# A change to a kernel

A Trainium2 kernel in Tile for eight cores. Each change is traced through the code before it is run; then its result is given, and at the end why.

## The inputs

From the reference program:

~~~python
kernel_name = 'mk_macaron_d2_jaxref_r8_c91a48'
~~~

The reference program's inputs, by name, type and shape, before any split over the cores:

~~~text
L0_attn_x: bfloat16 [2, 1024, 256]
L0_attn_w_qkv: bfloat16 [6144, 256]
L0_attn_w_out: bfloat16 [256, 2048]
L0_ffn_w_gate_up: bfloat16 [2048, 256]
L0_ffn_w_proj: bfloat16 [256, 1024]
L1_attn_W_Q: bfloat16 [256, 256]
L1_attn_W_K: bfloat16 [256, 256]
L1_attn_W_V: bfloat16 [256, 256]
L1_ffn_gate_w: bfloat16 [8, 256]
L1_ffn_gate_b: bfloat16 [8]
L1_ffn_W1: bfloat16 [8, 128, 256]
L1_ffn_W2: bfloat16 [8, 256, 128]
L1_ffn_W3: bfloat16 [8, 128, 256]
L1_ffn_Ws1: bfloat16 [128, 256]
L1_ffn_Ws2: bfloat16 [256, 128]
L1_ffn_Ws3: bfloat16 [128, 256]
~~~

## The kernel

This version passes the check below.

~~~python
import numpy as np
import ml_dtypes
from concourse import mybir, bass
BF = mybir.dt.bfloat16
HF = mybir.dt.float16
F32 = mybir.dt.float32
ACT = mybir.ActivationFunctionType
ALU = mybir.AluOpType
AX = mybir.AxisListType
GROUPS = [list(range(8))]
EPS_LN = 1e-5
EPS_RMS = float(np.finfo(np.float32).eps)
RZ_LO = 1e-30
RZ_HI = 1e25
SCALE = 1.0 / float(np.sqrt(128.0))
def input_shard_spec():
    eight = ("core_a", "core_b", "hbm")
    return {
        "L0_attn_x": ("core_a", ("core_b", "hbm"), None),
        "L0_ffn_w_gate_up": (eight, None),
        "L0_ffn_w_proj": (None, eight),
        "L0_attn_w_out": (None, eight),
        "L1_ffn_W1": (eight, None, None),
        "L1_ffn_W2": (eight, None, None),
        "L1_ffn_W3": (eight, None, None),
    }
def _bf(a):
    return np.ascontiguousarray(np.asarray(a, np.float32)).astype(ml_dtypes.bfloat16)
def _hf(a):
    return np.ascontiguousarray(np.asarray(a, np.float32)).astype(np.float16)
def _rope_tables():
    inv = 1.0 / 10000.0 ** (np.arange(0, 128, 2, dtype=np.float64) / 128)
    f = inv[:, None] * np.arange(1024, dtype=np.float64)[None, :]
    cos = np.concatenate([np.cos(f), np.cos(f)], 0)
    sin = np.concatenate([-np.sin(f), np.sin(f)], 0)
    return _hf(np.stack([cos, sin], 1))
def _xpos_tables():
    j = np.arange(128, dtype=np.float64)
    sv = (2 * j + 0.4 * 256) / (1.4 * 256)
    inv = 1.0 / 10000.0 ** (j / 128)
    n = np.arange(1024, dtype=np.float64)
    ang = inv[:, None] * n[None, :]
    lg = np.log(sv)[:, None] * (n / 64.0)[None, :] + np.log(0.96875) * n[None, :]
    qs, ks = np.exp(lg), np.exp(-lg)
    t = np.stack([np.cos(ang) * qs, np.sin(ang) * qs, np.cos(ang) * ks, np.sin(ang) * ks], 1)
    t = t.reshape(128, 4, 4, 256)
    return _bf(np.stack([t[:, :, r % 4, :] for r in range(8)], 0))
def _small_tables():
    w = np.zeros((8, 128, 4), np.float32)
    for r in range(8):
        for j in range(4):
            w[r, :, j] = 1.0 if j < r % 4 else 0.0
    return w
def kernel(tc, ins, outs):
    nc = tc.nc
    x_in = ins["L0_attn_x"]
    out = outs[0]
    rope_d = nc.inline_tensor(_rope_tables(), name="rope_tab")
    xpos_d = nc.inline_tensor(_xpos_tables(), name="xpos_tab")
    small_d = nc.inline_tensor(_small_tables(), name="small_tab")
    ident_d = nc.inline_tensor(_bf(np.eye(128)), name="ident_tab")
    identh_d = nc.inline_tensor(_hf(np.eye(128)), name="identh_tab")
    causal_d = nc.inline_tensor(_bf(np.triu(np.ones((128, 128)))), name="causal_tab")
    from contextlib import ExitStack
    with ExitStack() as es:
        P = es.enter_context(tc.sbuf_pool(name="persist", bufs=1))
        W = es.enter_context(tc.sbuf_pool(name="work", bufs=2))
        PS = es.enter_context(tc.psum_pool(name="ps", bufs=2))
        def pt(shape, dt, name):
            return P.tile(shape, dt, name=name)
        def ps_s():
            return PS.tile([128, 2, 512], F32, name="ps_s", tag="s", bufs=2)
        def ps_o():
            return PS.tile([128, 512], F32, name="ps_o", tag="o", bufs=2)
        def ps_m():
            return PS.tile([128, 512], F32, name="ps_m", tag="m", bufs=2)
        def ps_t(dt=BF):
            return PS.tile([128, 1024], dt, name="ps_t", tag="m", bufs=2)
        pid_sp = nc.sync.partition_id()
        pid_pe = nc.tensor.partition_id()
        x = pt([128, 2, 256], F32, "x")
        xb = pt([128, 2, 256], BF, "xb")
        nc.sync.dma_start(out=xb[:], in_=x_in[0].rearrange("(t p) d -> p t d", p=128))
        wgu = pt([128, 2, 256], BF, "wgu")
        nc.scalar.dma_start(out=wgu[:], in_=ins["L0_ffn_w_gate_up"][:, :].rearrange("(t p) d -> p t d", p=128))
        wpr = pt([128, 2, 128], BF, "wpr")
        nc.scalar.dma_start(out=wpr[:], in_=ins["L0_ffn_w_proj"][:, :].rearrange("(t p) h -> p t h", p=128))
        identh = pt([128, 128], HF, "identh")
        nc.sync.dma_start(out=identh[:], in_=identh_d[:, :])
        ident = pt([128, 128], BF, "ident")
        nc.sync.dma_start(out=ident[:], in_=ident_d[:, :])
        wqkv = pt([128, 3, 2, 256], BF, "wqkv")
        wq_r = ins["L0_attn_w_qkv"][:, :].rearrange("(s r t p) d -> s r p t d", s=3, r=8, p=128)
        for s_ in range(3):
            nc.sync.dma_start(out=wqkv[:, s_], in_=wq_r[s_, bass.ds(pid_sp, 1)].squeeze(0))
        wo = pt([128, 2, 256], BF, "wo")
        nc.scalar.dma_start(out=wo[:], in_=ins["L0_attn_w_out"][:, :].rearrange("(t p) h -> p t h", p=128))
        w13 = pt([128, 2, 256], BF, "w13")
        nc.scalar.dma_start(out=w13[:, 0, :], in_=ins["L1_ffn_W1"][0])
        nc.scalar.dma_start(out=w13[:, 1, :], in_=ins["L1_ffn_W3"][0])
        w2 = pt([128, 2, 128], BF, "w2")
        nc.scalar.dma_start(out=w2[:], in_=ins["L1_ffn_W2"][0].rearrange("(t p) i -> p t i", p=128))
        rope = pt([128, 2, 1024], HF, "rope")
        nc.sync.dma_start(out=rope[:], in_=rope_d[:, :, :])
        ws13 = pt([128, 2, 256], BF, "ws13")
        nc.sync.dma_start(out=ws13[:, 0, :], in_=ins["L1_ffn_Ws1"][:, :])
        nc.sync.dma_start(out=ws13[:, 1, :], in_=ins["L1_ffn_Ws3"][:, :])
        ws2 = pt([128, 2, 128], BF, "ws2")
        nc.sync.dma_start(out=ws2[:], in_=ins["L1_ffn_Ws2"][:, :].rearrange("(t p) i -> p t i", p=128))
        gw = pt([8, 256], BF, "gw")
        nc.sync.dma_start(out=gw[:], in_=ins["L1_ffn_gate_w"][:, :])
        gbb = pt([128, 8], BF, "gbb")
        nc.sync.dma_start(out=gbb[:], in_=ins["L1_ffn_gate_b"][:].unsqueeze(0).to_broadcast([128, 8]))
        wr = pt([128, 3, 2, 256], BF, "wr")
        for i, n in enumerate(("L1_attn_W_Q", "L1_attn_W_K", "L1_attn_W_V")):
            nc.sync.dma_start(out=wr[:, i], in_=ins[n][:, :].rearrange("(t p) o -> p t o", p=128))
        xpos = pt([128, 4, 256], BF, "xpos")
        nc.sync.dma_start(out=xpos[:], in_=xpos_d[bass.ds(pid_sp, 1)].squeeze(0))
        wm = pt([128, 4], F32, "wm")
        nc.sync.dma_start(out=wm[:], in_=small_d[bass.ds(pid_sp, 1)].squeeze(0))
        causal = pt([128, 128], BF, "causal")
        nc.sync.dma_start(out=causal[:], in_=causal_d[:, :])
        onesb = pt([128, 1], BF, "onesb")
        nc.vector.memset(onesb[:], 1.0)
        onesf = pt([128, 1], F32, "onesf")
        nc.vector.memset(onesf[:], 1.0)
        mhalf = pt([128, 2], F32, "mhalf")
        nc.gpsimd.memset(mhalf[:], -0.5)
        def quant(w, groups, n):
            wg = w.rearrange("p (g k) -> p g k", k=64)
            s = pt([128, groups], F32, f"qs{n}")
            nc.vector.tensor_reduce(out=s[:], in_=wg, axis=AX.X, op=ALU.add, apply_absolute_value=True)
            sb = pt([128, groups], BF, f"qsb{n}")
            nc.vector.tensor_scalar(out=sb[:], in0=s[:], scalar1=1.0 / 64, scalar2=1e-8, op0=ALU.mult, op1=ALU.max)
            th = pt([128, 2, groups], F32, f"qth{n}")
            k = 0.5 + 2.0 ** -9
            nc.vector.tensor_scalar(out=th[:, 0], in0=sb[:], scalar1=k, scalar2=None, op0=ALU.mult)
            nc.vector.tensor_scalar(out=th[:, 1], in0=sb[:], scalar1=-k, scalar2=None, op0=ALU.mult)
            a = pt([128, groups, 64], BF, f"qa{n}")
            b = pt([128, groups, 64], BF, f"qb{n}")
            shp = [128, groups, 64]
            nc.vector.tensor_tensor(out=a[:], in0=wg, in1=th[:, 0].unsqueeze(2).to_broadcast(shp), op=ALU.is_gt)
            nc.vector.tensor_tensor(out=b[:], in0=wg, in1=th[:, 1].unsqueeze(2).to_broadcast(shp), op=ALU.is_lt)
            nc.vector.tensor_tensor(out=a[:], in0=a[:], in1=b[:], op=ALU.subtract)
            nc.vector.tensor_tensor(out=b[:], in0=a[:], in1=sb[:].unsqueeze(2).to_broadcast(shp), op=ALU.mult)
            nc.vector.tensor_tensor(out=b[:], in0=b[:], in1=wg, op=ALU.subtract)
            nc.vector.tensor_tensor(out=b[:], in0=b[:], in1=wg, op=ALU.add)
            return b
        def transposes(blocks, dst, engine="v"):
            p = ps_t()
            for i, blk in enumerate(blocks):
                nc.tensor.transpose(p[:, i * 128:(i + 1) * 128], blk, ident[:])
            src = p[:, : 128 * len(blocks)]
            if engine == "v":
                nc.vector.tensor_copy(dst, src)
            else:
                nc.scalar.copy(dst, src)
        def exchange(dst, src, **kw):
            with tc.collective(replica_groups=GROUPS, shared_outs=[dst], sems=1) as cc:
                inc = cc.remote_dma_broadcast_einops(dst, src, remote_sem=cc.sems[0], **kw)
                cc.wait_inc(cc.sems[0], inc, acquire=[dst])
        AG = dict(repeat="R p f -> S p R f")
        A2A = dict(rearrange="R p (S f) -> S p R f")
        q_gu = quant(wgu[:].rearrange("p t d -> p (t d)"), 8, "gu")
        gu_m = pt([128, 512], BF, "gu_m")
        qg = q_gu[:].rearrange("p g k -> p (g k)")
        transposes([qg[:, t * 256 + dk * 128: t * 256 + dk * 128 + 128] for dk in range(2) for t in range(2)], gu_m[:], "s")
        guT = pt([128, 8, 512], BF, "guT")
        exchange(guT[:], gu_m[:], **AG)
        q_pr = quant(wpr[:].rearrange("p t h -> p (t h)"), 4, "pr")
        pr_m = pt([128, 256], BF, "pr_m")
        qp = q_pr[:].rearrange("p g k -> p (g k)")
        transposes([qp[:, t * 128:(t + 1) * 128] for t in range(2)], pr_m[:], "s")
        prT = pt([128, 8, 256], BF, "prT")
        exchange(prT[:], pr_m[:], **AG)
        def layernorm_T(dst, n):
            for t in range(2):
                st = W.tile([128, 6], F32, name="ln_st")
                nc.vector.bn_stats(out=st[:], in_=x[:, t, :])
                mv = W.tile([128, 2], F32, name="ln_mv")
                nc.vector.bn_aggr(out=mv[:], in_=st[:])
                ve = W.tile([128, 1], F32, name="ln_ve")
                nc.vector.tensor_scalar(out=ve[:], in0=mv[:, 1:2], scalar1=EPS_LN, scalar2=None, op0=ALU.add)
                rs = W.tile([128, 1], F32, name="ln_rs")
                nc.gpsimd.tensor_tensor(out=rs[:], in0=ve[:], in1=mhalf[:, 0:1], op=ALU.pow)
                xn = W.tile([128, 256], HF, name="ln_xn")
                nc.vector.tensor_scalar(out=xn[:], in0=x[:, t, :], scalar1=mv[:, 0:1], scalar2=rs[:], op0=ALU.subtract, op1=ALU.mult)
                p = ps_t(HF)
                for dk in range(2):
                    nc.tensor.transpose(p[:, dk * 128:(dk + 1) * 128], xn[:, dk * 128:(dk + 1) * 128], identh[:])
                nc.vector.tensor_copy(dst[:, :, t * 128:(t + 1) * 128], p[:, :256].rearrange("p (k n) -> p k n", k=2))
        def ffn(n, between=None):
            xnT = W.tile([128, 2, 256], HF, name="xnT")
            layernorm_T(xnT, n)
            res = between() if between else None
            hT = W.tile([128, 8, 256], BF, name="hT", bufs=1)
            hsq = W.tile([128, 8, 256], BF, name="hsq", bufs=1)
            for j2 in range(4):
                ps = ps_s()
                for gu in range(2):
                    for jj in range(2):
                        j = 2 * j2 + jj
                        for dk in range(2):
                            slot = gu * 4 + j // 2
                            lw = guT[:, slot, dk * 256 + (j % 2) * 128: dk * 256 + (j % 2) * 128 + 128]
                            nc.tensor.matmul(ps[:, gu, jj * 256:(jj + 1) * 256], lw, xnT[:, dk, :], start=dk == 0, stop=dk == 1)
                sg = W.tile([128, 512], BF, name="sg")
                nc.scalar.activation(sg[:], ps[:, 0, :], ACT.Silu)
                hv = hT[:, 2 * j2: 2 * j2 + 2, :].rearrange("p a b -> p (a b)")
                nc.vector.tensor_tensor(out=hv, in0=ps[:, 1, :], in1=sg[:], op=ALU.mult)
                nc.scalar.activation(hsq[:, 2 * j2: 2 * j2 + 2, :].rearrange("p a b -> p (a b)"), hv, ACT.Square)
            ss = ps_m()
            y = ps_o()
            for t in range(2):
                for j in range(8):
                    nc.tensor.matmul(y[:, t * 256:(t + 1) * 256], hT[:, j, t * 128:(t + 1) * 128], prT[:, j, :], start=j == 0, stop=j == 7)
            for t in range(2):
                for j in range(8):
                    nc.tensor.matmul(ss[:, t:t + 1], hsq[:, j, t * 128:(t + 1) * 128], onesb[:], start=j == 0, stop=j == 7)
            ms = W.tile([128, 2], F32, name="ms")
            nc.vector.tensor_scalar(out=ms[:], in0=ss[:, 0:2], scalar1=4.0 / 1024, scalar2=4.0 * EPS_RMS, op0=ALU.mult, op1=ALU.add)
            ir = W.tile([128, 2], F32, name="ir")
            nc.gpsimd.tensor_tensor(out=ir[:], in0=ms[:], in1=mhalf[:], op=ALU.pow)
            for t in range(2):
                nc.vector.scalar_tensor_tensor(out=x[:, t, :], in0=y[:, t * 256:(t + 1) * 256], scalar=ir[:, t:t + 1], in1=x[:, t, :], op0=ALU.mult, op1=ALU.add)
            return res
        def prep_rest():
            ex_m = pt([128, 768], BF, "ex_m")
            transposes([w13[:, a, dk * 128:(dk + 1) * 128] for a in range(2) for dk in range(2)] + [w2[:, t, :] for t in range(2)], ex_m[:], "s")
            wo_m = pt([128, 512], BF, "wo_m")
            transposes([wo[:, t, h * 128:(h + 1) * 128] for h in range(2) for t in range(2)], wo_m[:], "s")
            sh = pt([128, 768], BF, "sh")
            transposes([ws13[:, a, dk * 128:(dk + 1) * 128] for a in range(2) for dk in range(2)] + [ws2[:, t, :] for t in range(2)], sh[:], "s")
            qkvT = pt([128, 2, 768], BF, "qkvT")
            for dk in range(2):
                transposes([wqkv[:, s, h, dk * 128:(dk + 1) * 128] for s in range(3) for h in range(2)], qkvT[:, dk, :], "v")
            gwT = pt([128, 2, 8], BF, "gwT")
            p = ps_t()
            for dk in range(2):
                nc.tensor.transpose(p[:, dk * 8:(dk + 1) * 8], gw[:, dk * 128:(dk + 1) * 128], ident[:8, :8])
            nc.vector.tensor_copy(gwT[:].rearrange("p a b -> p (a b)"), p[:, :16])
            return ex_m, wo_m, sh, qkvT, gwT
        nc.vector.tensor_copy(x[:], xb[:])
        ex_m, wo_m, sh, qkvT, gwT = prep_rest()
        exT = pt([128, 8, 768], BF, "exT")
        exchange(exT[:], ex_m[:], **AG)
        woT = pt([128, 8, 512], BF, "woT")
        exchange(woT[:], wo_m[:], **AG)
        ffn(0)
        nc.scalar.preload_act_table(ACT.Exp)
        x0 = pt([128, 2, 256], F32, "x0")
        nc.gpsimd.tensor_copy(x0[:], x[:])
        XTm = pt([128, 2, 256], HF, "XTm")
        layernorm_T(XTm, 1)
        XT = pt([128, 8, 2, 256], HF, "XT")
        exchange(XT[:].rearrange("p r k n -> p r (k n)"), XTm[:].rearrange("p k n -> p (k n)"), **AG)
        qkT = pt([128, 2, 2, 2048], HF, "qkT")
        V = pt([128, 16, 2, 129], HF, "V")
        nc.gpsimd.memset(V[:, :, :, 128:129], 1.0)
        def project_qk(h, b):
            for s in (1, 0):
                raw = W.tile([128, 1024], HF, name="raw", bufs=3)
                ps = ps_s()
                for c in range(2):
                    for dk in range(2):
                        nc.tensor.matmul(
                            ps[:, c, :], qkvT[:, dk, (s * 2 + h) * 128:(s * 2 + h) * 128 + 128],
                            XT[:, 4 * b + 2 * c: 4 * b + 2 * c + 2, dk, :], start=dk == 0, stop=dk == 1)
                nc.scalar.copy(raw[:], ps[:].rearrange("p a b -> p (a b)"))
                swp = W.tile([128, 1024], HF, name="swp", bufs=3)
                nc.sync.dma_start(out=swp[0:64, :], in_=raw[64:128, :])
                nc.sync.dma_start(out=swp[64:128, :], in_=raw[0:64, :])
                dst = qkT[:, s, h, b * 1024:(b + 1) * 1024]
                nc.vector.tensor_tensor(out=dst, in0=raw[:], in1=rope[:, 0, :], op=ALU.mult)
                nc.vector.tensor_tensor(out=swp[:], in0=swp[:], in1=rope[:, 1, :], op=ALU.mult)
                nc.vector.tensor_tensor(out=dst, in0=dst, in1=swp[:], op=ALU.add)
        def project_v(b):
            for q in range(4):
                pv = ps_o()
                for t in range(2):
                    tt = b * 8 + q * 2 + t
                    for dk in range(2):
                        nc.tensor.matmul(pv[:, t * 256:(t + 1) * 256], XT[:, tt // 2, dk, (tt % 2) * 128:(tt % 2) * 128 + 128], qkvT[:, dk, 512:768], start=dk == 0, stop=dk == 1)
                nc.vector.tensor_copy(V[:, b * 8 + q * 2: b * 8 + q * 2 + 2, :, 0:128], pv[:].rearrange("p (a h d) -> p a h d", a=2, h=2))
        OTm = {}
        OT = {}
        for h in range(2):
            for t in range(2):
                OTm[h, t] = pt([128, 1024], HF, f"OTm{h}{t}")
                OT[h, t] = pt([128, 8, 128], HF, f"OT{h}{t}")
        rzall = pt([128, 32], F32, "rzall")
        def unit(h, t, b):
            qv = qkT[:, 0, h, b * 1024:(b + 1) * 1024].rearrange("p (o u n) -> p o u n", o=4, u=2)[:, :, t, :]
            Pt = W.tile([128, 8, 512], BF, name="Pt", bufs=2)
            for j in range(4):
                ps = ps_s()
                for c in range(2):
                    kt = 2 * j + c
                    nc.tensor.matmul(ps[:, c, :], qkT[:, 1, h, b * 1024 + kt * 128: b * 1024 + kt * 128 + 128], qv, start=True, stop=True)
                nc.scalar.activation(Pt[:, 2 * j:2 * j + 2, :].rearrange("p a b -> p (a b)"), ps[:].rearrange("p a b -> p (a b)"), ACT.Exp, scale=SCALE)
            tp = ps_t(HF)
            os = W.tile([128, 4, 128], HF, name="os")
            for g in range(2):
                o = ps_o()
                for qq in range(2):
                    q = 2 * g + qq
                    for kt in range(8):
                        nc.tensor.matmul(o[:, qq * 129:(qq + 1) * 129], Pt[:, kt, q * 128:(q + 1) * 128], V[:, b * 8 + kt, h, :], start=kt == 0, stop=kt == 7)
                ov = o[:, 0:258].rearrange("p (a c) -> p a c", c=129)
                c0 = h * 16 + t * 8 + b * 4 + g * 2
                rz = rzall[:, c0:c0 + 2].unsqueeze(2)
                nc.vector.reciprocal(out=rz, in_=ov[:, :, 128:129])
                nc.vector.tensor_tensor(out=os[:, 2 * g:2 * g + 2, :], in0=ov[:, :, 0:128], in1=rz.to_broadcast([128, 2, 128]), op=ALU.mult)
                for qq in range(2):
                    q = 2 * g + qq
                    nc.tensor.transpose(tp[:, q * 128:(q + 1) * 128], os[:, q, :], identh[:])
            nc.vector.tensor_copy(OTm[h, t][:, b * 512:(b + 1) * 512], tp[:, 0:512])
        def slow_attention():
            for h in range(2):
                for t in range(2):
                    for c in range(8):
                        b = c // 4
                        q0 = c * 256 + t * 128
                        ps = ps_s()
                        for k in range(2):
                            nc.tensor.matmul(ps[:, k, :], qkT[:, 0, h, q0:q0 + 128], qkT[:, 1, h, b * 1024 + k * 512: b * 1024 + k * 512 + 512], start=True, stop=True)
                        pv = ps[:].rearrange("p a b -> p (a b)")
                        mx = W.tile([128, 2], F32, name="sl_mx")
                        nc.vector.tensor_reduce(out=mx[:, 0:1], in_=pv, axis=AX.X, op=ALU.max)
                        nc.vector.tensor_scalar(out=mx[:, 1:2], in0=mx[:, 0:1], scalar1=-SCALE, scalar2=None, op0=ALU.mult)
                        pe = W.tile([128, 2, 512], F32, name="sl_pe", bufs=1)
                        pe_f = pe[:].rearrange("p a b -> p (a b)")
                        nc.scalar.activation(pe_f, pv, ACT.Exp, bias=mx[:, 1:2], scale=SCALE)
                        zz = W.tile([128, 1], F32, name="sl_z")
                        nc.vector.tensor_reduce(out=zz[:], in_=pe_f, axis=AX.X, op=ALU.add)
                        nc.vector.reciprocal(out=zz[:], in_=zz[:])
                        pn = W.tile([128, 1024], HF, name="raw", bufs=3)
                        nc.vector.tensor_scalar(out=pn[:], in0=pe_f, scalar1=zz[:], scalar2=None, op0=ALU.mult)
                        tp = ps_t(HF)
                        for kt in range(8):
                            nc.tensor.transpose(tp[:, kt * 128:(kt + 1) * 128], pn[:, kt * 128:(kt + 1) * 128], identh[:])
                        pT = W.tile([128, 1024], HF, name="swp", bufs=3)
                        nc.scalar.copy(pT[:], tp[:])
                        o = ps_o()
                        for kt in range(8):
                            nc.tensor.matmul(o[:, 0:128], V[:, b * 8 + kt, h, 0:128], pT[:, kt * 128:(kt + 1) * 128], start=kt == 0, stop=kt == 7)
                        nc.vector.tensor_copy(OTm[h, t][:, c * 128:(c + 1) * 128], o[:, 0:128])
                    exchange(OT[h, t][:], OTm[h, t][:], **A2A)
        def outproj(h):
            y = ps_m()
            for t in range(2):
                for s in range(8):
                    nc.tensor.matmul(y[:, t * 256:(t + 1) * 256], OT[h, t][:, s, :], woT[:, s, h * 256:(h + 1) * 256], start=s == 0, stop=s == 7)
            nc.vector.tensor_tensor(out=x[:].rearrange("p t d -> p (t d)"), in0=y[:], in1=x[:].rearrange("p t d -> p (t d)"), op=ALU.add)
        for b in range(2):
            project_qk(0, b)
            project_v(b)
        for t in range(2):
            for b in range(2):
                unit(0, t, b)
                if t == 0:
                    project_qk(1, b)
            exchange(OT[0, t][:], OTm[0, t][:], **A2A)
        for t in range(2):
            for b in range(2):
                unit(1, t, b)
            exchange(OT[1, t][:], OTm[1, t][:], **A2A)
            if t == 0:
                outproj(0)
        nc.scalar.preload_act_table(ACT.Silu)
        outproj(1)
        def softmax_check():
            ok = W.tile([128, 32], F32, name="ok")
            nc.vector.tensor_scalar(out=ok[:], in0=rzall[:], scalar1=RZ_LO, scalar2=None, op0=ALU.is_ge)
            nc.vector.scalar_tensor_tensor(out=ok[:], in0=rzall[:], scalar=RZ_HI, in1=ok[:], op0=ALU.is_le, op1=ALU.mult)
            okm = pt([128, 1], F32, "okm")
            nc.vector.tensor_reduce(out=okm[:], in_=ok[:], axis=AX.X, op=ALU.add)
            okg = pt([128, 8, 1], F32, "okg")
            exchange(okg[:], okm[:], **AG)
            oks = W.tile([128, 1], F32, name="oks")
            nc.vector.tensor_reduce(out=oks[:], in_=okg[:].rearrange("p r c -> p (r c)"), axis=AX.X, op=ALU.add)
            cnt = ps_m()
            nc.tensor.matmul(cnt[0:1, 0:1], oks[:], onesf[:], start=True, stop=True)
            bad = pt([1, 1], mybir.dt.int32, "bad")
            nc.vector.tensor_scalar(out=bad[:], in0=cnt[0:1, 0:1], scalar1=8.0 * 128 * 32 - 0.5, scalar2=None, op0=ALU.is_lt)
            return nc.values_load(bad[0:1, 0:1], min_val=0, max_val=1, skip_runtime_bounds_check_because="comparison result")
        unsafe = ffn(1, softmax_check)
        def moe(n):
            xnT = W.tile([128, 2, 256], HF, name="xnT")
            layernorm_T(xnT, 2 + n)
            lg = ps_m()
            for t in range(2):
                for dk in range(2):
                    nc.tensor.matmul(lg[:, t * 8:(t + 1) * 8], xnT[:, dk, t * 128:(t + 1) * 128], gwT[:, dk, :], start=dk == 0, stop=dk == 1)
            lgs = lg[:, 0:16].rearrange("p (t e) -> p t e", t=2)
            mx = W.tile([128, 2], F32, name="g_mx")
            nc.vector.tensor_reduce(out=mx[:], in_=lgs, axis=AX.X, op=ALU.max)
            sh3 = [128, 2, 8]
            xs = W.tile(sh3, F32, name="g_xs")
            nc.vector.tensor_tensor(out=xs[:], in0=lgs, in1=mx[:].unsqueeze(2).to_broadcast(sh3), op=ALU.subtract)
            th = W.tile(sh3, F32, name="g_th")
            nc.scalar.activation(th[:], xs[:], ACT.Tanh, scale=0.5)
            dn = W.tile(sh3, F32, name="g_dn")
            nc.vector.tensor_scalar(out=dn[:], in0=th[:], scalar1=-1.0, scalar2=1.0, op0=ALU.mult, op1=ALU.add)
            nc.vector.reciprocal(out=dn[:], in_=dn[:])
            ex = W.tile(sh3, F32, name="g_ex")
            nc.vector.scalar_tensor_tensor(out=ex[:], in0=th[:], scalar=1.0, in1=dn[:], op0=ALU.add, op1=ALU.mult)
            sm = W.tile([128, 2], F32, name="g_sm")
            nc.vector.tensor_reduce(out=sm[:], in_=ex[:], axis=AX.X, op=ALU.add)
            nc.vector.reciprocal(out=sm[:], in_=sm[:])
            nc.vector.tensor_tensor(out=ex[:], in0=ex[:], in1=sm[:].unsqueeze(2).to_broadcast(sh3), op=ALU.mult)
            bi = W.tile(sh3, F32, name="g_bi")
            nc.vector.tensor_tensor(out=bi[:], in0=ex[:], in1=gbb[:].unsqueeze(1).to_broadcast(sh3), op=ALU.add)
            dw = W.tile(sh3, BF, name="g_dw")
            for t in range(2):
                m8 = W.tile([128, 8], F32, name="g_m8")
                nc.vector.max(out=m8[:], in_=bi[:, t, :])
                nc.vector.scalar_tensor_tensor(out=dw[:, t, :], in0=bi[:, t, :], scalar=m8[:, 1:2], in1=ex[:, t, :], op0=ALU.is_ge, op1=ALU.mult)
            y = ps_o()
            hs = []
            def second(e2, hT):
                for k, e in enumerate(e2):
                    w2t = exT[:, e, 512:768] if e < 8 else sh[:, 512:768]
                    for t in range(2):
                        nc.tensor.matmul(y[:, t * 256:(t + 1) * 256], hT[:, k, t * 128:(t + 1) * 128], w2t, start=(e == 8 and t == 0), stop=e == 7, skip_group_check=True)
            groups = [(8,), (0, 1), (2, 3), (4, 5), (6, 7)]
            for e2 in groups:
                ps = ps_s()
                ne = len(e2)
                for a in range(2):
                    for k, e in enumerate(e2):
                        src = exT[:, e, :] if e < 8 else sh[:]
                        for dk in range(2):
                            nc.tensor.matmul(ps[:, a, k * 256:(k + 1) * 256], src[:, a * 256 + dk * 128: a * 256 + dk * 128 + 128], xnT[:, dk, :], start=dk == 0, stop=dk == 1)
                sg = W.tile([128, 512], HF, name="sgm")
                nc.scalar.activation(sg[:, :ne * 256], ps[:, 0, :ne * 256], ACT.Silu)
                hT = W.tile([128, 2, 256], HF, name="mhT", bufs=3)
                hv = hT[:, :ne, :].rearrange("p a b -> p (a b)")
                nc.vector.tensor_tensor(out=hv, in0=ps[:, 1, :ne * 256], in1=sg[:, :ne * 256], op=ALU.mult)
                if e2[0] < 8:
                    db = ps_m()
                    for k, e in enumerate(e2):
                        for t in range(2):
                            c0 = k * 256 + t * 128
                            nc.tensor.matmul(db[:, c0:c0 + 128], dw[:, t, e:e + 1].to_broadcast([128, 128]), ident[:], start=True, stop=True)
                    nc.vector.tensor_tensor(out=hv, in0=db[:], in1=hv, op=ALU.mult)
                second(e2, hT)
            for t in range(2):
                nc.vector.scalar_tensor_tensor(out=x[:, t, :], in0=y[:, t * 256:(t + 1) * 256], scalar=0.5, in1=x[:, t, :], op0=ALU.mult, op1=ALU.add)
        moe(0)
        with tc.If(unsafe != 0):
            nc.vector.tensor_copy(x[:], x0[:])
            slow_attention()
            outproj(0)
            outproj(1)
            ffn(1)
            moe(0)
        rxT = W.tile([128, 2, 256], HF, name="xnT")
        layernorm_T(rxT, 3)
        qk = []
        for s in (1, 0):
            ps = ps_s()
            for half in range(2):
                for dk in range(2):
                    nc.tensor.matmul(ps[:, half, 0:256], wr[:, s, dk, half::2], rxT[:, dk, :], start=dk == 0, stop=dk == 1)
            ct, sn = xpos[:, 2 * s, :], xpos[:, 2 * s + 1, :]
            dst = W.tile([128, 2, 256], BF, name=f"rqk{s}", bufs=1)
            t1 = W.tile([128, 2, 256], F32, name="rt1")
            t2 = W.tile([128, 2, 256], F32, name="rt2")
            bc = [128, 2, 256]
            nc.vector.tensor_tensor(out=t1[:], in0=ps[:, :, 0:256], in1=ct.unsqueeze(1).to_broadcast(bc), op=ALU.mult)
            nc.vector.tensor_tensor(out=t2[:], in0=ps[:, :, 0:256], in1=sn.unsqueeze(1).to_broadcast(bc), op=ALU.mult)
            nc.vector.tensor_tensor(out=dst[:, 0], in0=t1[:, 0], in1=t2[:, 1], op=ALU.subtract)
            nc.vector.tensor_tensor(out=dst[:, 1], in0=t1[:, 1], in1=t2[:, 0], op=ALU.add)
            qk.append(dst)
        Kr, Qr = qk
        pv = ps_o()
        for t in range(2):
            for dk in range(2):
                nc.tensor.matmul(pv[:, t * 256:(t + 1) * 256], rxT[:, dk, t * 128:(t + 1) * 128], wr[:, 2, dk, :], start=dk == 0, stop=dk == 1)
        Vr = W.tile([128, 2, 256], BF, name="Vr", bufs=1)
        nc.scalar.copy(Vr[:].rearrange("p a b -> p (a b)"), pv[:])
        Kt = W.tile([128, 2, 2, 128], BF, name="Kt", bufs=1)
        transposes([Kr[:, half, mt * 128:(mt + 1) * 128] for mt in range(2) for half in range(2)], Kt[:].rearrange("p a b c -> p (a b c)"), "s")
        pu = ps_o()
        for half in range(2):
            for mt in range(2):
                nc.tensor.matmul(pu[:, half * 256:(half + 1) * 256], Kt[:, mt, half, :], Vr[:, mt, :], start=mt == 0, stop=mt == 1)
        Um = W.tile([128, 512], BF, name="Um", bufs=1)
        nc.scalar.copy(Um[:], pu[:])
        U = pt([128, 8, 512], BF, "U")
        exchange(U[:], Um[:], **AG)
        pa = ps_s()
        for half in range(2):
            nc.tensor.matmul(pa[:, 0, 0:256], Kr[:, half, 0:128], Qr[:, half, :], start=half == 0, stop=half == 1)
        for half in range(2):
            nc.tensor.matmul(pa[:, 1, 0:128], Kr[:, half, 128:256], Qr[:, half, 128:256], start=half == 0, stop=half == 1)
        at = W.tile([128, 3, 128], BF, name="at", bufs=1)
        nc.vector.tensor_tensor(out=at[:, 0], in0=pa[:, 0, 0:128], in1=causal[:], op=ALU.mult)
        nc.scalar.copy(at[:, 1], pa[:, 0, 128:256])
        nc.vector.tensor_tensor(out=at[:, 2], in0=pa[:, 1, 0:128], in1=causal[:], op=ALU.mult)
        Qm = W.tile([128, 3, 2, 256], BF, name="Qm", bufs=1)
        for j in range(3):
            nc.vector.tensor_scalar(out=Qm[:, j], in0=Qr[:], scalar1=wm[:, j:j + 1], scalar2=None, op0=ALU.mult)
        Us = W.tile([128, 3, 512], BF, name="Us", bufs=1)
        base = nc.sync.snap((pid_sp // 4) * 4)
        nc.sync.dma_start(out=Us[:], in_=U[:, bass.ds(base, 3), :])
        po = ps_o()
        for t in range(2):
            ov = po[:, t * 256:(t + 1) * 256]
            if t == 0:
                nc.tensor.matmul(ov, at[:, 0], Vr[:, 0], start=True, stop=False)
            else:
                nc.tensor.matmul(ov, at[:, 1], Vr[:, 0], start=True, stop=False)
                nc.tensor.matmul(ov, at[:, 2], Vr[:, 1], start=False, stop=False)
            for j in range(3):
                for half in range(2):
                    nc.tensor.matmul(ov, Qm[:, j, half, t * 128:(t + 1) * 128], Us[:, j, half * 256:(half + 1) * 256], start=False, stop=(j == 2 and half == 1))
        nc.vector.tensor_tensor(out=x[:].rearrange("p t d -> p (t d)"), in0=po[:], in1=x[:].rearrange("p t d -> p (t d)"), op=ALU.add)
        moe(1)
        fo = pt([128, 512], BF, "fo")
        nc.vector.tensor_copy(fo[:], x[:].rearrange("p t d -> p (t d)"))
        full = U
        exchange(full[:], fo[:], **AG)
        nc.sync.dma_start(
            out=out[:, :, :].rearrange("b (r t p) d -> p (b r) t d", r=4, t=2, p=128),
            in_=full[:].rearrange("p r (t d) -> p r t d", t=2))
~~~

## The check

Each version is built for the chip and then run in the instruction-level simulator with its race detector on. The run must end, and the outputs must be finite and agree with the reference within bounds. A version can fail by a data race, a semaphore race, a deadlock, NaN or inf, wrong values, a read of memory that it has not written, or a refusal by the build. The simulator fills memory that was never written with NaN and refuses most reads of bytes that still belong to an earlier tile. Tile gives a tile its slot at its first write; tiles of one tag take their slots in the order in which the code first writes them, while other ready work may be reordered; a deadlock over slots is found when the kernel is built. The race detector takes semaphore waits and drains, with what follows from them, as order. Queue order serves between TensorE's matmuls and transposes, except in the row-tile case below; on another engine it does not order a compute instruction's write after an earlier compute instruction's read, whatever the distance. It also counts as data races, when nothing orders them, two engines on one PSUM bank and 32-partition quadrant, reads included; two matmuls from different row tiles of one tiling mode into one bank and quadrant; and two Pool instructions in which different Q7 cores both read or both write the same 16 partitions, the cores being counted from each operand's start partition. A wait on an engine's compute instruction covers its earlier compute instructions. Most reads of SBUF or PSUM bytes last written under another tensor's name are refused, padding included.

## Change 1, to the kernel above

~~~diff
--- before.py
+++ after.py
@@ -124,27 +124,33 @@
         nc.vector.memset(onesb[:], 1.0)
         onesf = pt([128, 1], F32, "onesf")
         nc.vector.memset(onesf[:], 1.0)
-        mhalf = pt([128, 2], F32, "mhalf")
-        nc.gpsimd.memset(mhalf[:], -0.5)
-        def quant(w, groups, n):
+        zer = pt([128, 512], BF, "zer")
+        nc.vector.memset(zer[:], 0.0)
+        junk = pt([128, 2], F32, "junk")
+        def warm(n):
+            d = ps_o()
+            for _ in range(n):
+                nc.tensor.matmul(d[:, 0:256], zer[:, 0:128], zer[:, 0:256], start=True, stop=True)
+        def quant(w, groups, n, eng=None):
+            eng = eng or nc.vector
             wg = w.rearrange("p (g k) -> p g k", k=64)
             s = pt([128, groups], F32, f"qs{n}")
             nc.vector.tensor_reduce(out=s[:], in_=wg, axis=AX.X, op=ALU.add, apply_absolute_value=True)
             sb = pt([128, groups], BF, f"qsb{n}")
-            nc.vector.tensor_scalar(out=sb[:], in0=s[:], scalar1=1.0 / 64, scalar2=1e-8, op0=ALU.mult, op1=ALU.max)
+            eng.tensor_scalar(out=sb[:], in0=s[:], scalar1=1.0 / 64, scalar2=1e-8, op0=ALU.mult, op1=ALU.max)
             th = pt([128, 2, groups], F32, f"qth{n}")
             k = 0.5 + 2.0 ** -9
-            nc.vector.tensor_scalar(out=th[:, 0], in0=sb[:], scalar1=k, scalar2=None, op0=ALU.mult)
-            nc.vector.tensor_scalar(out=th[:, 1], in0=sb[:], scalar1=-k, scalar2=None, op0=ALU.mult)
+            eng.tensor_scalar(out=th[:, 0], in0=sb[:], scalar1=k, scalar2=None, op0=ALU.mult)
+            eng.tensor_scalar(out=th[:, 1], in0=sb[:], scalar1=-k, scalar2=None, op0=ALU.mult)
             a = pt([128, groups, 64], BF, f"qa{n}")
             b = pt([128, groups, 64], BF, f"qb{n}")
             shp = [128, groups, 64]
-            nc.vector.tensor_tensor(out=a[:], in0=wg, in1=th[:, 0].unsqueeze(2).to_broadcast(shp), op=ALU.is_gt)
-            nc.vector.tensor_tensor(out=b[:], in0=wg, in1=th[:, 1].unsqueeze(2).to_broadcast(shp), op=ALU.is_lt)
-            nc.vector.tensor_tensor(out=a[:], in0=a[:], in1=b[:], op=ALU.subtract)
-            nc.vector.tensor_tensor(out=b[:], in0=a[:], in1=sb[:].unsqueeze(2).to_broadcast(shp), op=ALU.mult)
-            nc.vector.tensor_tensor(out=b[:], in0=b[:], in1=wg, op=ALU.subtract)
-            nc.vector.tensor_tensor(out=b[:], in0=b[:], in1=wg, op=ALU.add)
+            eng.tensor_tensor(out=a[:], in0=wg, in1=th[:, 0].unsqueeze(2).to_broadcast(shp), op=ALU.is_gt)
+            eng.tensor_tensor(out=b[:], in0=wg, in1=th[:, 1].unsqueeze(2).to_broadcast(shp), op=ALU.is_lt)
+            eng.tensor_tensor(out=a[:], in0=a[:], in1=b[:], op=ALU.subtract)
+            eng.tensor_tensor(out=b[:], in0=a[:], in1=sb[:].unsqueeze(2).to_broadcast(shp), op=ALU.mult)
+            eng.tensor_tensor(out=b[:], in0=b[:], in1=wg, op=ALU.subtract)
+            eng.tensor_tensor(out=b[:], in0=b[:], in1=wg, op=ALU.add)
             return b
         def transposes(blocks, dst, engine="v"):
             p = ps_t()
@@ -161,37 +167,42 @@
                 cc.wait_inc(cc.sems[0], inc, acquire=[dst])
         AG = dict(repeat="R p f -> S p R f")
         A2A = dict(rearrange="R p (S f) -> S p R f")
-        q_gu = quant(wgu[:].rearrange("p t d -> p (t d)"), 8, "gu")
+        wgf = wgu[:].rearrange("p t d -> p (t d)")
+        q_gu = quant(wgf[:, 0:384], 6, "gu")
+        q_g2 = quant(wgf[:, 384:512], 2, "g2", nc.gpsimd)
         gu_m = pt([128, 512], BF, "gu_m")
         qg = q_gu[:].rearrange("p g k -> p (g k)")
-        transposes([qg[:, t * 256 + dk * 128: t * 256 + dk * 128 + 128] for dk in range(2) for t in range(2)], gu_m[:], "s")
+        qg2 = q_g2[:].rearrange("p g k -> p (g k)")
+        transposes([qg[:, 0:128], qg[:, 256:384], qg[:, 128:256], qg2], gu_m[:], "s")
         guT = pt([128, 8, 512], BF, "guT")
         exchange(guT[:], gu_m[:], **AG)
-        q_pr = quant(wpr[:].rearrange("p t h -> p (t h)"), 4, "pr")
-        pr_m = pt([128, 256], BF, "pr_m")
+        q_pr = quant(wpr[:].rearrange("p t h -> p (t h)"), 4, "pr", nc.gpsimd)
+        po_m = pt([128, 768], BF, "po_m")
         qp = q_pr[:].rearrange("p g k -> p (g k)")
-        transposes([qp[:, t * 128:(t + 1) * 128] for t in range(2)], pr_m[:], "s")
-        prT = pt([128, 8, 256], BF, "prT")
-        exchange(prT[:], pr_m[:], **AG)
-        def layernorm_T(dst, n):
-            for t in range(2):
+        transposes([qp[:, t * 128:(t + 1) * 128] for t in range(2)], po_m[:, 0:256], "s")
+        transposes([wo[:, t, h * 128:(h + 1) * 128] for h in range(2) for t in range(2)], po_m[:, 256:768], "s")
+        prwoT = pt([128, 8, 768], BF, "prwoT")
+        exchange(prwoT[:], po_m[:], **AG)
+        prT, woT = prwoT[:, :, 0:256], prwoT[:, :, 256:768]
+        def layernorm_T(dst, upd=None):
+            for t in range(2):
+                if upd:
+                    upd(t)
                 st = W.tile([128, 6], F32, name="ln_st")
                 nc.vector.bn_stats(out=st[:], in_=x[:, t, :])
                 mv = W.tile([128, 2], F32, name="ln_mv")
                 nc.vector.bn_aggr(out=mv[:], in_=st[:])
-                ve = W.tile([128, 1], F32, name="ln_ve")
-                nc.vector.tensor_scalar(out=ve[:], in0=mv[:, 1:2], scalar1=EPS_LN, scalar2=None, op0=ALU.add)
                 rs = W.tile([128, 1], F32, name="ln_rs")
-                nc.gpsimd.tensor_tensor(out=rs[:], in0=ve[:], in1=mhalf[:, 0:1], op=ALU.pow)
+                nc.gpsimd.tensor_scalar(out=rs[:], in0=mv[:, 1:2], scalar1=EPS_LN, scalar2=-0.5, op0=ALU.add, op1=ALU.pow)
                 xn = W.tile([128, 256], HF, name="ln_xn")
                 nc.vector.tensor_scalar(out=xn[:], in0=x[:, t, :], scalar1=mv[:, 0:1], scalar2=rs[:], op0=ALU.subtract, op1=ALU.mult)
                 p = ps_t(HF)
                 for dk in range(2):
                     nc.tensor.transpose(p[:, dk * 128:(dk + 1) * 128], xn[:, dk * 128:(dk + 1) * 128], identh[:])
                 nc.vector.tensor_copy(dst[:, :, t * 128:(t + 1) * 128], p[:, :256].rearrange("p (k n) -> p k n", k=2))
-        def ffn(n, between=None):
+        def ffn(n, upd=None, between=None):
             xnT = W.tile([128, 2, 256], HF, name="xnT")
-            layernorm_T(xnT, n)
+            layernorm_T(xnT, upd)
             res = between() if between else None
             hT = W.tile([128, 8, 256], BF, name="hT", bufs=1)
             hsq = W.tile([128, 8, 256], BF, name="hsq", bufs=1)
@@ -213,22 +224,22 @@
             y = ps_o()
             for t in range(2):
                 for j in range(8):
+                    nc.tensor.matmul(ss[:, t:t + 1], hsq[:, j, t * 128:(t + 1) * 128], onesb[:], start=j == 0, stop=j == 7)
+                for j in range(8):
                     nc.tensor.matmul(y[:, t * 256:(t + 1) * 256], hT[:, j, t * 128:(t + 1) * 128], prT[:, j, :], start=j == 0, stop=j == 7)
-            for t in range(2):
-                for j in range(8):
-                    nc.tensor.matmul(ss[:, t:t + 1], hsq[:, j, t * 128:(t + 1) * 128], onesb[:], start=j == 0, stop=j == 7)
-            ms = W.tile([128, 2], F32, name="ms")
-            nc.vector.tensor_scalar(out=ms[:], in0=ss[:, 0:2], scalar1=4.0 / 1024, scalar2=4.0 * EPS_RMS, op0=ALU.mult, op1=ALU.add)
-            ir = W.tile([128, 2], F32, name="ir")
-            nc.gpsimd.tensor_tensor(out=ir[:], in0=ms[:], in1=mhalf[:], op=ALU.pow)
-            for t in range(2):
-                nc.vector.scalar_tensor_tensor(out=x[:, t, :], in0=y[:, t * 256:(t + 1) * 256], scalar=ir[:, t:t + 1], in1=x[:, t, :], op0=ALU.mult, op1=ALU.add)
-            return res
+            irs = []
+            for t in range(2):
+                ms = W.tile([128, 1], F32, name="ms")
+                nc.vector.tensor_scalar(out=ms[:], in0=ss[:, t:t + 1], scalar1=4.0 / 1024, scalar2=4.0 * EPS_RMS, op0=ALU.mult, op1=ALU.add)
+                ir = W.tile([128, 1], F32, name="ir", bufs=4)
+                nc.gpsimd.tensor_scalar(out=ir[:], in0=ms[:], scalar1=-0.5, scalar2=None, op0=ALU.pow)
+                irs.append(ir)
+            def update(t):
+                nc.vector.scalar_tensor_tensor(out=x[:, t, :], in0=y[:, t * 256:(t + 1) * 256], scalar=irs[t][:], in1=x[:, t, :], op0=ALU.mult, op1=ALU.add)
+            return update, res
         def prep_rest():
             ex_m = pt([128, 768], BF, "ex_m")
             transposes([w13[:, a, dk * 128:(dk + 1) * 128] for a in range(2) for dk in range(2)] + [w2[:, t, :] for t in range(2)], ex_m[:], "s")
-            wo_m = pt([128, 512], BF, "wo_m")
-            transposes([wo[:, t, h * 128:(h + 1) * 128] for h in range(2) for t in range(2)], wo_m[:], "s")
             sh = pt([128, 768], BF, "sh")
             transposes([ws13[:, a, dk * 128:(dk + 1) * 128] for a in range(2) for dk in range(2)] + [ws2[:, t, :] for t in range(2)], sh[:], "s")
             qkvT = pt([128, 2, 768], BF, "qkvT")
@@ -239,19 +250,19 @@
             for dk in range(2):
                 nc.tensor.transpose(p[:, dk * 8:(dk + 1) * 8], gw[:, dk * 128:(dk + 1) * 128], ident[:8, :8])
             nc.vector.tensor_copy(gwT[:].rearrange("p a b -> p (a b)"), p[:, :16])
-            return ex_m, wo_m, sh, qkvT, gwT
-        nc.vector.tensor_copy(x[:], xb[:])
-        ex_m, wo_m, sh, qkvT, gwT = prep_rest()
+            return ex_m, sh, qkvT, gwT
+        nc.scalar.copy(x[:], xb[:])
+        ex_m, sh, qkvT, gwT = prep_rest()
         exT = pt([128, 8, 768], BF, "exT")
-        exchange(exT[:], ex_m[:], **AG)
-        woT = pt([128, 8, 512], BF, "woT")
-        exchange(woT[:], wo_m[:], **AG)
-        ffn(0)
-        nc.scalar.preload_act_table(ACT.Exp)
+        warm(30)
+        upd, _ = ffn(0)
+        warm(26)
         x0 = pt([128, 2, 256], F32, "x0")
+        XTm = pt([128, 2, 256], HF, "XTm")
+        layernorm_T(XTm, upd)
+        nc.scalar.activation(junk[:, 0:1], XTm[:, 0, 0:1], ACT.Exp, scale=0.0)
         nc.gpsimd.tensor_copy(x0[:], x[:])
-        XTm = pt([128, 2, 256], HF, "XTm")
-        layernorm_T(XTm, 1)
+        warm(50)
         XT = pt([128, 8, 2, 256], HF, "XT")
         exchange(XT[:].rearrange("p r k n -> p r (k n)"), XTm[:].rearrange("p k n -> p (k n)"), **AG)
         qkT = pt([128, 2, 2, 2048], HF, "qkT")
@@ -351,7 +362,9 @@
             for t in range(2):
                 for s in range(8):
                     nc.tensor.matmul(y[:, t * 256:(t + 1) * 256], OT[h, t][:, s, :], woT[:, s, h * 256:(h + 1) * 256], start=s == 0, stop=s == 7)
-            nc.vector.tensor_tensor(out=x[:].rearrange("p t d -> p (t d)"), in0=y[:], in1=x[:].rearrange("p t d -> p (t d)"), op=ALU.add)
+            def update(t):
+                nc.vector.tensor_tensor(out=x[:, t, :], in0=y[:, t * 256:(t + 1) * 256], in1=x[:, t, :], op=ALU.add)
+            return update
         for b in range(2):
             project_qk(0, b)
             project_v(b)
@@ -360,15 +373,21 @@
                 unit(0, t, b)
                 if t == 0:
                     project_qk(1, b)
+            if t == 1:
+                exchange(exT[:], ex_m[:], **AG)
             exchange(OT[0, t][:], OTm[0, t][:], **A2A)
         for t in range(2):
             for b in range(2):
                 unit(1, t, b)
             exchange(OT[1, t][:], OTm[1, t][:], **A2A)
             if t == 0:
-                outproj(0)
-        nc.scalar.preload_act_table(ACT.Silu)
-        outproj(1)
+                u = outproj(0)
+                u(0)
+                u(1)
+        nc.scalar.activation(junk[:, 1:2], OTm[1, 1][:, 512:513], ACT.Silu, scale=0.0)
+        warm(12)
+        upd = outproj(1)
+        warm(20)
         def softmax_check():
             ok = W.tile([128, 32], F32, name="ok")
             nc.vector.tensor_scalar(out=ok[:], in0=rzall[:], scalar1=RZ_LO, scalar2=None, op0=ALU.is_ge)
@@ -384,10 +403,11 @@
             bad = pt([1, 1], mybir.dt.int32, "bad")
             nc.vector.tensor_scalar(out=bad[:], in0=cnt[0:1, 0:1], scalar1=8.0 * 128 * 32 - 0.5, scalar2=None, op0=ALU.is_lt)
             return nc.values_load(bad[0:1, 0:1], min_val=0, max_val=1, skip_runtime_bounds_check_because="comparison result")
-        unsafe = ffn(1, softmax_check)
-        def moe(n):
+        upd, unsafe = ffn(1, upd, softmax_check)
+        warm(26)
+        def moe(n, upd):
             xnT = W.tile([128, 2, 256], HF, name="xnT")
-            layernorm_T(xnT, 2 + n)
+            layernorm_T(xnT, upd)
             lg = ps_m()
             for t in range(2):
                 for dk in range(2):
@@ -445,18 +465,22 @@
                             nc.tensor.matmul(db[:, c0:c0 + 128], dw[:, t, e:e + 1].to_broadcast([128, 128]), ident[:], start=True, stop=True)
                     nc.vector.tensor_tensor(out=hv, in0=db[:], in1=hv, op=ALU.mult)
                 second(e2, hT)
-            for t in range(2):
+            def update(t):
                 nc.vector.scalar_tensor_tensor(out=x[:, t, :], in0=y[:, t * 256:(t + 1) * 256], scalar=0.5, in1=x[:, t, :], op0=ALU.mult, op1=ALU.add)
-        moe(0)
+            return update
+        def both(u):
+            u(0)
+            u(1)
+        both(moe(0, upd))
         with tc.If(unsafe != 0):
             nc.vector.tensor_copy(x[:], x0[:])
             slow_attention()
-            outproj(0)
-            outproj(1)
-            ffn(1)
-            moe(0)
+            both(outproj(0))
+            upd, _ = ffn(1, outproj(1))
+            both(moe(0, upd))
+        warm(20)
         rxT = W.tile([128, 2, 256], HF, name="xnT")
-        layernorm_T(rxT, 3)
+        layernorm_T(rxT)
         qk = []
         for s in (1, 0):
             ps = ps_s()
@@ -490,6 +514,7 @@
         nc.scalar.copy(Um[:], pu[:])
         U = pt([128, 8, 512], BF, "U")
         exchange(U[:], Um[:], **AG)
+        warm(16)
         pa = ps_s()
         for half in range(2):
             nc.tensor.matmul(pa[:, 0, 0:256], Kr[:, half, 0:128], Qr[:, half, :], start=half == 0, stop=half == 1)
@@ -516,8 +541,10 @@
             for j in range(3):
                 for half in range(2):
                     nc.tensor.matmul(ov, Qm[:, j, half, t * 128:(t + 1) * 128], Us[:, j, half * 256:(half + 1) * 256], start=False, stop=(j == 2 and half == 1))
-        nc.vector.tensor_tensor(out=x[:].rearrange("p t d -> p (t d)"), in0=po[:], in1=x[:].rearrange("p t d -> p (t d)"), op=ALU.add)
-        moe(1)
+        warm(20)
+        def update_r(t):
+            nc.vector.tensor_tensor(out=x[:, t, :], in0=po[:, t * 256:(t + 1) * 256], in1=x[:, t, :], op=ALU.add)
+        both(moe(1, update_r))
         fo = pt([128, 512], BF, "fo")
         nc.vector.tensor_copy(fo[:], x[:].rearrange("p t d -> p (t d)"))
         full = U
~~~

### Trace

1. Hunks in diff order.
- Constants and `quant`: `mhalf` goes; `zer` [128,512] bf16, `junk` [128,2] fp32 and `warm(n)` (a `ps_o` tile, tag "o") come. `quant` gains `eng`.
- Gate/up split: six groups on VectorE, two on GpSimd. `po_m` joins the projection and `wo` blocks; one exchange fills `prwoT` [128,8,768], and `prT`/`woT` become views.
- `layernorm_T`: `n` replaced by `upd`; `ve` folded into a GpSimd `tensor_scalar` add-then-pow.
- `ffn`: ss/y matmuls reordered per t; `ms`, `ir` become [128,1], `ir` with bufs=4; the x update is returned as a closure.
- `prep_rest` loses `wo_m`; `x` is now cast on ScalarE; the `ex_m` exchange moves into attention; table preloads become `junk` activations.
- `outproj` and `moe` return closures; callers pass outproj(1)'s into the next layernorm and apply the others at once. Several `warm` calls are added.

2. Does the block order in `gu_m` survive the split? The old list ran dk outer, t inner, at offset t*256+dk*128: 0, 256, 128, 384. The new list is `qg[:, 0:128], qg[:, 256:384], qg[:, 128:256], qg2`. `q_gu` covers columns 0..383 as [128,6,64], and `qg2` covers 384..511 as [128,2,64]. The order is 0, 256, 128, 384, the same. Group boundaries are multiples of 64, so no scale group is cut.

3. Are the GpSimd operands legal? Every operand of the moved operations (`s`, `wg`, `th`, `sb`, `a`, `b`) is in SBUF, and `tensor_reduce` along the free axis stays on VectorE. In the layernorm, `mv[:, 1:2]` is SBUF. In `ffn`, the PSUM read `in0=ss[:, t:t + 1]` stays on `nc.vector`, and only `ms` reaches GpSimd. The Trainium skill bars GpSimd from PSUM; no moved operand is there. It does not say whether pow is allowed as a `tensor_scalar` operation on Pool; the old code used `ALU.pow` on that engine in tensor form, which suggests support without proving this form.

4. Do consecutive Pool operations race? In the chain for "pr", is_gt writes a, is_lt writes b, subtract reads both and writes a, mult reads a and overwrites b. The overwrite of b follows a read of b by the subtract, and queue order does not cover that. But mult also reads the a that the subtract wrote, so it needs a wait on the subtract's completion, which covers the read too. The last two steps write b in place, each depending on the one before. All operands start at partition 0, so core k always has partitions 16k..16k+15. No overlap between different cores arises.

5. Is the arithmetic of the rsqrt unchanged? Before: `ve = var + EPS_LN`, then ve^-0.5. Now `op0=ALU.add, op1=ALU.pow` with EPS_LN and -0.5. For `ir`, ms^-0.5 with ms = 4*mean + 4*eps. These are equal. No use of `mhalf` is left: its two consumers are both rewritten.

6. `prwoT` views: `prT[:, j, :]` is 256 wide, and `woT[:, s, h*256:(h+1)*256]` stays inside 512. `po_m` columns 0:256 are written by two transposes and 256:768 by four in the former h, t order. All 768 are written before the exchange. Bytes: 8*768*2 = 12288 = 4096 + 8192 of the old pair. `po_m` 1536 = 512 + 1024. Growth is essentially `zer`, 1 KiB, plus small tiles; no space question follows.

7. PSUM slots of tag "o" (2). Could a deferred `y` starve `warm`? First trip: `warm(30)` takes slot 0, ffn(0)'s `y` slot 1, `warm(26)` slot 0 again once released. `layernorm_T(XTm, upd)` then reads `y` at t=0 and t=1 and frees slot 1, and `warm(50)` follows. At most one live `y` and one `d` exist. Middle: ffn(1) `y`, `warm(26)`, then moe(0): both updates run in its layernorm before moe's `y = ps_o()` is first written. Last: `pu`, `warm(16)`, `po`, `warm(20)`, then `update_r(0)`, `update_r(1)` before moe's `y`. Two slots suffice on each trip.

8. Tag "m" (2) is tighter, since outproj's `y` is `ps_m` and now outlives its function. `upd = outproj(1)` holds slot A; `warm(20)` uses "o". In layernorm, upd(0) reads A; `p` for t=0 takes B; upd(1) reads A for the last time; `p` for t=1 can have A, or B after the copy out. `cnt` and `ss` come later. In the If, `both(outproj(0))` finishes before `ffn(1, outproj(1))` allocates. No circular wait is found.

9. Do the accumulation bits hold with the new order? ss t=0 finishes (j=7), y t=0 finishes, then ss t=1 starts with `start=True`, clearing bits in its own bank, whose t=0 column is already complete. y likewise lies in another bank. The bits are cleared, not the data, as the Trainium skill states for `first_mm`. The `warm` matmuls each use start and stop on a tile of their own, with `zer` set by memset first. All use K=128, one row tile, so TensorE queue order settles their rewrites.

10. Bank sharing between engines: VectorE reads ss[:, 0:1] while PE could write ss[:, 1:2]. The read is traced after all ss matmuls, and same-bank accesses of two engines are serialised. upd(1) reading `y` runs beside transposes into `p`, a different bank.

11. Deferred x writes: does any reader see x before an update? ffn(0)'s update runs inside `layernorm_T(XTm, upd)` at each t before `bn_stats`; `x0` is copied afterwards, then outproj(0) adds through `u(0)`, `u(1)`. outproj(1)'s update runs in ffn(1), ffn(1)'s in moe(0), moe(0)'s by `both` before the If. Inside the If the chain is the same. `irs[t]` takes two of four `ir` slots per ffn, and each is consumed before another ffn begins. `update_r` runs within moe(1), whose own closure `both` applies before `fo`. No update is lost or doubled.

12. `exT` is now exchanged at `if t == 1` after unit(0,1,1). Its first reader is `second` and the expert matmuls in moe(0), later in the trace and after `cc.wait_inc(... acquire=[dst])`. `ex_m` is persistent and written once. Every core runs the same sequence, so the collectives match. The internals of the collective's semaphores are not printed; each exchange still asks for its own sem.

13. `junk`: `XTm[:, 0, 0:1]` is written by layernorm; `OTm[1, 1][:, 512:513]` by unit(1,1,1). Scale 0 gives exp(0)=1 and silu(0)=0 for finite inputs, and nothing reads `junk`. Table loads are placed by the compiler ahead of activations, so losing the preloads costs at most time.

14. Weighing: no certain fault turned up. The riskiest new access is the late read of outproj's `y` in the "m" pool, closed by upd(1) coming before the second `ps_t(HF)` write. What remains open is the builder's view of Pool `tensor_scalar` with pow and of mixed dtypes there. The forecast is that the version builds, runs and agrees with the reference.

Verdict before the run: it passes the check (chance of passing: 83 in 100).

### Result

The version was refused by the build.

~~~text
AssertionError: tensor_tensor on nc.gpsimd: is_gt with in0 dt.bfloat16, in1 dt.float32 and out dt.bfloat16 has no Pool-engine datapath: with a floating-point out the Pool engine runs only pow, or add, subtract and mult on floating-point inputs (neuron-cc: NCC_IBIR766 "the Pool engine only supports pow/add/subtract/mult for float TensorTensor", or NCC_IXCG966 / NCC_IXCG083 when in0 is a 32- or 64-bit integer); use nc.vector.tensor_tensor
~~~

## Trying a fix

The message refuses a Pool `tensor_tensor` with op is_gt, in0 bfloat16, in1 float32 and out bfloat16: with a floating-point output, Pool has only pow, add, subtract and mult there. That is the line writing `a` from `wg` and `th[:, 0]`. The "gu" call takes `nc.vector` by default; `q_g2 = quant(wgf[:, 384:512], 2, "g2", nc.gpsimd)` is the first call to bring Pool to it. The change set this off by rewriting `nc.vector.tensor_tensor` as `eng.tensor_tensor` on every line. The is_lt line has the same dtypes and the same slip, and the "pr" call would repeat both. The repair can give the two comparisons an engine that has them in this form. Pinning them to `nc.vector` mends both calls and leaves subtract, mult and add, which the message allows, on Pool.

~~~diff
--- before.py
+++ after.py
@@ -146,6 +146,6 @@
             b = pt([128, groups, 64], BF, f"qb{n}")
             shp = [128, groups, 64]
-            eng.tensor_tensor(out=a[:], in0=wg, in1=th[:, 0].unsqueeze(2).to_broadcast(shp), op=ALU.is_gt)
-            eng.tensor_tensor(out=b[:], in0=wg, in1=th[:, 1].unsqueeze(2).to_broadcast(shp), op=ALU.is_lt)
+            nc.vector.tensor_tensor(out=a[:], in0=wg, in1=th[:, 0].unsqueeze(2).to_broadcast(shp), op=ALU.is_gt)
+            nc.vector.tensor_tensor(out=b[:], in0=wg, in1=th[:, 1].unsqueeze(2).to_broadcast(shp), op=ALU.is_lt)
             eng.tensor_tensor(out=a[:], in0=a[:], in1=b[:], op=ALU.subtract)
             eng.tensor_tensor(out=b[:], in0=a[:], in1=sb[:].unsqueeze(2).to_broadcast(shp), op=ALU.mult)
~~~

Both comparisons run on VectorE with the dtypes of the passing kernel, and the four remaining Pool `tensor_tensor` lines use only allowed operations. The new handovers of `th`, `a` and `b` between VectorE and Pool are dependencies that Tile guards; no tile is added. The Pool `tensor_scalar` with mult and max came before the refused line and was likely accepted. The forms with pow come later and could still be refused, which is the main remaining risk. Chance of passing: 82 in 100.

The patched version was refused by the build.

~~~text
AssertionError: tensor_scalar on nc.gpsimd: op0=add and op1=pow must each be one of bypass, add, subtract, mult, max, min, is_equal, is_gt, is_ge, is_le, is_lt, the Pool engine's TENSOR_SCALAR op set (neuron-cc: NCC_IXCG966 "Instruction engine check failed (Pool)"; a bit-vector op pair is a Vector-engine-only form there, NCC_IBIR766). not_equal and the bit-vector ops run on nc.vector.tensor_scalar; divide, pow, mod and abs_max on neither engine's tensor_scalar
~~~

### A second try, on top of the first

The first fault is gone: the build passed both comparisons and stopped at another that the first hid. The message refuses a Pool `tensor_scalar` with op0=add and op1=pow, since pow is outside that instruction's set. This is the `rs` line of `layernorm_T`, where the change folded the `ve` step into one instruction; trace step 14 had left this form open. The `ir` line of `ffn` carries the same slip with op0=pow. `nc.vector.tensor_scalar` has no pow either, by the same message. What a repair must supply is pow in tensor form, which the first message allows on Pool and the passing kernel used, so the constant `mhalf` must return. Adding EPS_LN stays a Pool `tensor_scalar`, an allowed op, so VectorE gains no step; `ir` needs only its pow replaced, and its split per `t` stays.

~~~diff
--- before.py
+++ after.py
@@ -125,4 +125,6 @@
         onesf = pt([128, 1], F32, "onesf")
         nc.vector.memset(onesf[:], 1.0)
+        mhalf = pt([128, 1], F32, "mhalf")
+        nc.gpsimd.memset(mhalf[:], -0.5)
         zer = pt([128, 512], BF, "zer")
         nc.vector.memset(zer[:], 0.0)
@@ -194,5 +196,6 @@
                 nc.vector.bn_aggr(out=mv[:], in_=st[:])
                 rs = W.tile([128, 1], F32, name="ln_rs")
-                nc.gpsimd.tensor_scalar(out=rs[:], in0=mv[:, 1:2], scalar1=EPS_LN, scalar2=-0.5, op0=ALU.add, op1=ALU.pow)
+                nc.gpsimd.tensor_scalar(out=rs[:], in0=mv[:, 1:2], scalar1=EPS_LN, scalar2=None, op0=ALU.add)
+                nc.gpsimd.tensor_tensor(out=rs[:], in0=rs[:], in1=mhalf[:], op=ALU.pow)
                 xn = W.tile([128, 256], HF, name="ln_xn")
                 nc.vector.tensor_scalar(out=xn[:], in0=x[:, t, :], scalar1=mv[:, 0:1], scalar2=rs[:], op0=ALU.subtract, op1=ALU.mult)
@@ -233,5 +236,5 @@
                 nc.vector.tensor_scalar(out=ms[:], in0=ss[:, t:t + 1], scalar1=4.0 / 1024, scalar2=4.0 * EPS_RMS, op0=ALU.mult, op1=ALU.add)
                 ir = W.tile([128, 1], F32, name="ir", bufs=4)
-                nc.gpsimd.tensor_scalar(out=ir[:], in0=ms[:], scalar1=-0.5, scalar2=None, op0=ALU.pow)
+                nc.gpsimd.tensor_tensor(out=ir[:], in0=ms[:], in1=mhalf[:], op=ALU.pow)
                 irs.append(ir)
             def update(t):
~~~

Both pow steps now take the float32 tensor form of the passing kernel, and no pow is left in a `tensor_scalar`. The in-place step on `rs` reads and writes one column with every core on its own partitions, and Tile orders it after the add. `mhalf` adds one small persistent tile. What remains is a later fault still hidden, in the `warm` tiles, the deferred `x` updates or the moved exchange; the trace's slot counts speak against one. Chance of passing: 84 in 100.

The patched version passed the check.

The run confirms that the build accepts the patched version and that it passes; the patched version was not run on a chip. The patch cures both refusals. It gives up Pool for the comparisons of "g2" and "pr", and the single-instruction add-then-pow in `layernorm_T`. The second try says a repair "must supply" pow in tensor form; other ways to form the value are open. No run tested the `rs` and `ir` hunks separately.

## Why change 1 failed

Both rules come from the build's messages: an engine accepts an operation only in an instruction form that has it. For Pool, comparisons fail in a `tensor_tensor` with floating-point output, though its `tensor_scalar` has them, not_equal apart; pow is the reverse case. Before the change, `quant` ran wholly on `nc.vector`, and Pool took its powers from `mhalf` as a tensor operand, so neither limit was met.

On a chip. The build refuses this version, so no program exists and nothing reaches a chip.

The trace in hindsight. Step 3 went wrong. It lists "`wg`, `th`, `sb`, `a`, `b`", finds them all in SBUF and so treats the moved operations as settled. Memory was checked, but `is_gt` and `is_lt` on Pool were never questioned. Its doubt about pow as a `tensor_scalar` was sound, and step 14 kept it open; the second run bore it out. Step 5 compared only the values of the two rsqrt forms.

The printed code gave a warning: in the kernel above, the only GpSimd `tensor_tensor` calls are the two with `op=ALU.pow`, while every comparison stands on `nc.vector`. Neither a Pool comparison nor a `tensor_scalar` pow had a precedent there. That shows the risk; the refusals themselves need the builder's rules.

Step 4 orders "is_gt writes a, is_lt writes b" as Pool operations without asking whether Pool has them, so that part of its argument concerns a program that was never built. Steps 8 and 14 put upd(1)'s read of outproj's `y` before the second `ps_t(HF)` write; the code calls `upd(t)` ahead of that tile, so this holds in traced order.

To carry over. When elementwise work moves to another engine or into another instruction form, check each ALU operation against that engine, that form and the dtypes, as well as the memory: by the builder's messages Pool has no comparison such as `is_gt` in a `tensor_tensor` with floating-point output, and neither Pool nor VectorE has pow in a `tensor_scalar`.
